# Bounding how many indirect row gathers the GpSimd queue keeps in flight in the embedding stage

A Trainium2 kernel in raw Bass, reviewed for correctness before it was run.

## The reference

~~~python
import numpy as np
import jax
import jax.numpy as jnp
def _softmax(x, axis=-1):
    return jax.nn.softmax(x, axis=axis)
def _gelu(x):
    return jax.nn.gelu(x, approximate=True)
def _silu(x):
    return jax.nn.silu(x)
def _sigmoid(x):
    return jax.nn.sigmoid(x)
def _layernorm(x, axis=-1, eps=1e-05):
    m = jnp.mean(x, axis=axis, keepdims=True)
    v = jnp.var(x, axis=axis, keepdims=True)
    return (x - m) / jnp.sqrt(v + eps)
def _scatter_add(tgt, idx, src, axis=0):
    return tgt.at[idx].add(src)
def _segment_sum(src, seg, n):
    return jax.ops.segment_sum(src, seg, n)
kernel_name = 'mk_dlrm_tower_d1_rec_r8_5889e6'
def setup_inputs(seed: int=0):
    np.random.seed(seed)
    _w = jnp.asarray
    def _rec_inputs():
        import jax
        import jax.numpy as jnp
        _tk = jax.random.key(seed)
        dense_ctx = jax.random.normal(jax.random.fold_in(_tk, 190), (512, 16), jnp.float32)
        ids = jnp.stack([jax.random.randint(jax.random.fold_in(_tk, 200 + f), (512,), 0, v, jnp.int32) for f, v in enumerate([1250, 1250, 12500, 1250, 12500, 1250, 12500, 1250, 1000, 12500, 125000, 1250, 1250, 12500, 12500, 125000, 1250, 1000, 1250, 125000, 1250, 1000, 1250, 12500, 1250, 1250, 1250, 1250, 1250, 1250, 1250, 1250])], axis=1)
        tbl_0 = 0.05 * jax.random.normal(jax.random.fold_in(_tk, 500 + 0), (1250, 64), jnp.float32)
        tbl_1 = 0.05 * jax.random.normal(jax.random.fold_in(_tk, 500 + 1), (1250, 64), jnp.float32)
        tbl_2 = 0.05 * jax.random.normal(jax.random.fold_in(_tk, 500 + 2), (12500, 64), jnp.float32)
        tbl_3 = 0.05 * jax.random.normal(jax.random.fold_in(_tk, 500 + 3), (1250, 64), jnp.float32)
        tbl_4 = 0.05 * jax.random.normal(jax.random.fold_in(_tk, 500 + 4), (12500, 64), jnp.float32)
        tbl_5 = 0.05 * jax.random.normal(jax.random.fold_in(_tk, 500 + 5), (1250, 64), jnp.float32)
        tbl_6 = 0.05 * jax.random.normal(jax.random.fold_in(_tk, 500 + 6), (12500, 64), jnp.float32)
        tbl_7 = 0.05 * jax.random.normal(jax.random.fold_in(_tk, 500 + 7), (1250, 64), jnp.float32)
        tbl_8 = 0.05 * jax.random.normal(jax.random.fold_in(_tk, 500 + 8), (1000, 64), jnp.float32)
        tbl_9 = 0.05 * jax.random.normal(jax.random.fold_in(_tk, 500 + 9), (12500, 64), jnp.float32)
        tbl_10 = 0.05 * jax.random.normal(jax.random.fold_in(_tk, 500 + 10), (125000, 64), jnp.float32)
        tbl_11 = 0.05 * jax.random.normal(jax.random.fold_in(_tk, 500 + 11), (1250, 64), jnp.float32)
        tbl_12 = 0.05 * jax.random.normal(jax.random.fold_in(_tk, 500 + 12), (1250, 64), jnp.float32)
        tbl_13 = 0.05 * jax.random.normal(jax.random.fold_in(_tk, 500 + 13), (12500, 64), jnp.float32)
        tbl_14 = 0.05 * jax.random.normal(jax.random.fold_in(_tk, 500 + 14), (12500, 64), jnp.float32)
        tbl_15 = 0.05 * jax.random.normal(jax.random.fold_in(_tk, 500 + 15), (125000, 64), jnp.float32)
        tbl_16 = 0.05 * jax.random.normal(jax.random.fold_in(_tk, 500 + 16), (1250, 64), jnp.float32)
        tbl_17 = 0.05 * jax.random.normal(jax.random.fold_in(_tk, 500 + 17), (1000, 64), jnp.float32)
        tbl_18 = 0.05 * jax.random.normal(jax.random.fold_in(_tk, 500 + 18), (1250, 64), jnp.float32)
        tbl_19 = 0.05 * jax.random.normal(jax.random.fold_in(_tk, 500 + 19), (125000, 64), jnp.float32)
        tbl_20 = 0.05 * jax.random.normal(jax.random.fold_in(_tk, 500 + 20), (1250, 64), jnp.float32)
        tbl_21 = 0.05 * jax.random.normal(jax.random.fold_in(_tk, 500 + 21), (1000, 64), jnp.float32)
        tbl_22 = 0.05 * jax.random.normal(jax.random.fold_in(_tk, 500 + 22), (1250, 64), jnp.float32)
        tbl_23 = 0.05 * jax.random.normal(jax.random.fold_in(_tk, 500 + 23), (12500, 64), jnp.float32)
        tbl_24 = 0.05 * jax.random.normal(jax.random.fold_in(_tk, 500 + 24), (1250, 64), jnp.float32)
        tbl_25 = 0.05 * jax.random.normal(jax.random.fold_in(_tk, 500 + 25), (1250, 64), jnp.float32)
        tbl_26 = 0.05 * jax.random.normal(jax.random.fold_in(_tk, 500 + 26), (1250, 64), jnp.float32)
        tbl_27 = 0.05 * jax.random.normal(jax.random.fold_in(_tk, 500 + 27), (1250, 64), jnp.float32)
        tbl_28 = 0.05 * jax.random.normal(jax.random.fold_in(_tk, 500 + 28), (1250, 64), jnp.float32)
        tbl_29 = 0.05 * jax.random.normal(jax.random.fold_in(_tk, 500 + 29), (1250, 64), jnp.float32)
        tbl_30 = 0.05 * jax.random.normal(jax.random.fold_in(_tk, 500 + 30), (1250, 64), jnp.float32)
        tbl_31 = 0.05 * jax.random.normal(jax.random.fold_in(_tk, 500 + 31), (1250, 64), jnp.float32)
        _rk = jax.random.fold_in(_tk, 7)
        W_top1 = 0.0606339 * jax.random.normal(jax.random.fold_in(_tk, 801), (272, 512), jnp.float32)
        W_top2 = 0.0441942 * jax.random.normal(jax.random.fold_in(_tk, 802), (512, 256), jnp.float32)
        W_top3 = 0.0625 * jax.random.normal(jax.random.fold_in(_tk, 803), (256, 1), jnp.float32)
        b_top1 = jnp.zeros((512,), jnp.float32)
        b_top2 = jnp.zeros((256,), jnp.float32)
        return (dense_ctx, ids, tbl_0, tbl_1, tbl_2, tbl_3, tbl_4, tbl_5, tbl_6, tbl_7, tbl_8, tbl_9, tbl_10, tbl_11, tbl_12, tbl_13, tbl_14, tbl_15, tbl_16, tbl_17, tbl_18, tbl_19, tbl_20, tbl_21, tbl_22, tbl_23, tbl_24, tbl_25, tbl_26, tbl_27, tbl_28, tbl_29, tbl_30, tbl_31, W_top1, b_top1, W_top2, b_top2, W_top3)
    dense_ctx, ids, tbl_0, tbl_1, tbl_2, tbl_3, tbl_4, tbl_5, tbl_6, tbl_7, tbl_8, tbl_9, tbl_10, tbl_11, tbl_12, tbl_13, tbl_14, tbl_15, tbl_16, tbl_17, tbl_18, tbl_19, tbl_20, tbl_21, tbl_22, tbl_23, tbl_24, tbl_25, tbl_26, tbl_27, tbl_28, tbl_29, tbl_30, tbl_31, W_top1, b_top1, W_top2, b_top2, W_top3 = _rec_inputs()
    def _L0_rec_setup():
        import jax, jax.numpy as jnp
        import numpy as np
        EMB_DIM = 64
        NUM_FIELDS = 32
        NUM_PAIRS = NUM_FIELDS * (NUM_FIELDS - 1) // 2
        D1 = 256
        BATCH = 256
        key = jax.random.key(seed)
        k1, k2, k3 = jax.random.split(key, 3)
        feat_emb = jax.random.normal(k1, (BATCH, NUM_FIELDS, EMB_DIM), dtype=jnp.float32)
        lim_k = float(np.sqrt(6.0 / (EMB_DIM + EMB_DIM)))
        kernel = jax.random.uniform(k2, (EMB_DIM, NUM_PAIRS, EMB_DIM), minval=-lim_k, maxval=lim_k, dtype=jnp.float32)
        lim_w = float(np.sqrt(6.0 / (NUM_PAIRS + D1)))
        W = jax.random.uniform(k3, (D1, NUM_PAIRS), minval=-lim_w, maxval=lim_w, dtype=jnp.float32)
        b = jnp.zeros((D1,), dtype=jnp.float32)
        return {'feat_emb': feat_emb, 'kernel': kernel, 'W': W, 'b': b}
    _L0_rec_all = _L0_rec_setup()
    _L0_rec_in = {k: v for k, v in _L0_rec_all.items() if k in ('kernel', 'W', 'b')}
    del _L0_rec_all
    return {'dense_ctx': dense_ctx, 'ids': ids, 'tbl_0': tbl_0, 'tbl_1': tbl_1, 'tbl_2': tbl_2, 'tbl_3': tbl_3, 'tbl_4': tbl_4, 'tbl_5': tbl_5, 'tbl_6': tbl_6, 'tbl_7': tbl_7, 'tbl_8': tbl_8, 'tbl_9': tbl_9, 'tbl_10': tbl_10, 'tbl_11': tbl_11, 'tbl_12': tbl_12, 'tbl_13': tbl_13, 'tbl_14': tbl_14, 'tbl_15': tbl_15, 'tbl_16': tbl_16, 'tbl_17': tbl_17, 'tbl_18': tbl_18, 'tbl_19': tbl_19, 'tbl_20': tbl_20, 'tbl_21': tbl_21, 'tbl_22': tbl_22, 'tbl_23': tbl_23, 'tbl_24': tbl_24, 'tbl_25': tbl_25, 'tbl_26': tbl_26, 'tbl_27': tbl_27, 'tbl_28': tbl_28, 'tbl_29': tbl_29, 'tbl_30': tbl_30, 'tbl_31': tbl_31, 'W_top1': W_top1, 'b_top1': b_top1, 'W_top2': W_top2, 'b_top2': b_top2, 'W_top3': W_top3, 'L0_rec_kernel': _L0_rec_in['kernel'], 'L0_rec_W': _L0_rec_in['W'], 'L0_rec_b': _L0_rec_in['b']}
def reference(dense_ctx, ids, tbl_0, tbl_1, tbl_2, tbl_3, tbl_4, tbl_5, tbl_6, tbl_7, tbl_8, tbl_9, tbl_10, tbl_11, tbl_12, tbl_13, tbl_14, tbl_15, tbl_16, tbl_17, tbl_18, tbl_19, tbl_20, tbl_21, tbl_22, tbl_23, tbl_24, tbl_25, tbl_26, tbl_27, tbl_28, tbl_29, tbl_30, tbl_31, W_top1, b_top1, W_top2, b_top2, W_top3, L0_rec_kernel, L0_rec_W, L0_rec_b):
    import jax
    import jax.numpy as jnp
    def _L0_rec_ref(feat_emb, kernel, W, b):
        import jax, jax.numpy as jnp
        import numpy as np
        EMB_DIM = 64
        NUM_FIELDS = 32
        NUM_PAIRS = NUM_FIELDS * (NUM_FIELDS - 1) // 2
        D1 = 256
        BATCH = 256
        num_fields = feat_emb.shape[1]
        rows, cols = np.triu_indices(num_fields, k=1)
        p = feat_emb[:, rows, :]
        q = feat_emb[:, cols, :]
        pij = jnp.einsum('bpe,dpe,bpd->bp', p, kernel, q)
        return pij @ W.T + b
    e = jnp.stack([tbl_0[ids[:, 0]], tbl_1[ids[:, 1]], tbl_2[ids[:, 2]], tbl_3[ids[:, 3]], tbl_4[ids[:, 4]], tbl_5[ids[:, 5]], tbl_6[ids[:, 6]], tbl_7[ids[:, 7]], tbl_8[ids[:, 8]], tbl_9[ids[:, 9]], tbl_10[ids[:, 10]], tbl_11[ids[:, 11]], tbl_12[ids[:, 12]], tbl_13[ids[:, 13]], tbl_14[ids[:, 14]], tbl_15[ids[:, 15]], tbl_16[ids[:, 16]], tbl_17[ids[:, 17]], tbl_18[ids[:, 18]], tbl_19[ids[:, 19]], tbl_20[ids[:, 20]], tbl_21[ids[:, 21]], tbl_22[ids[:, 22]], tbl_23[ids[:, 23]], tbl_24[ids[:, 24]], tbl_25[ids[:, 25]], tbl_26[ids[:, 26]], tbl_27[ids[:, 27]], tbl_28[ids[:, 28]], tbl_29[ids[:, 29]], tbl_30[ids[:, 30]], tbl_31[ids[:, 31]]], axis=1)
    z = _L0_rec_ref(e, L0_rec_kernel, L0_rec_W, L0_rec_b)
    z = z.reshape(z.shape[0], -1)
    h = jnp.concatenate([z, dense_ctx], axis=1)
    h = jnp.maximum(h @ W_top1 + b_top1, 0.0)
    h = jnp.maximum(h @ W_top2 + b_top2, 0.0)
    y = h @ W_top3
    return y
_drawn_inputs = setup_inputs
def setup_inputs(seed=0):
    import zlib
    import numpy as np
    out = dict(_drawn_inputs(seed))
    spreads = {'b_top1': (0.0, 0.1), 'b_top2': (0.0, 0.1), 'L0_rec_b': (0.0, 0.1)}
    factors = {'tbl_0': 3.544,
     'tbl_1': 3.084,
     'tbl_2': 3.098,
     'tbl_3': 3.146,
     'tbl_4': 3.324,
     'tbl_5': 3.166,
     'tbl_6': 3.274,
     'tbl_7': 3.158,
     'tbl_8': 3.543,
     'tbl_9': 3.114,
     'tbl_10': 3.307,
     'tbl_11': 3.13,
     'tbl_12': 3.101,
     'tbl_13': 3.432,
     'tbl_14': 3.234,
     'tbl_15': 3.398,
     'tbl_16': 3.589,
     'tbl_17': 3.242,
     'tbl_18': 3.342,
     'tbl_19': 3.062,
     'tbl_20': 3.251,
     'tbl_21': 3.523,
     'tbl_22': 3.643,
     'tbl_23': 2.97,
     'tbl_24': 3.563,
     'tbl_25': 3.021,
     'tbl_26': 3.108,
     'tbl_27': 3.375,
     'tbl_28': 3.229,
     'tbl_29': 3.384,
     'tbl_30': 3.373,
     'tbl_31': 3.405}
    for name, (base, spread) in spreads.items():
        noise = np.random.default_rng([zlib.crc32(name.encode()), seed]).standard_normal(out[name].shape)
        drawn = base * np.exp(spread * noise) if base else spread * noise
        out[name] = jnp.asarray(drawn.astype(out[name].dtype))
    for name, factor in factors.items():
        out[name] = (out[name] * factor).astype(out[name].dtype)
    return out
~~~

## The kernel before

This version passed the check below.

~~~python
from contextlib import ExitStack
import concourse.bass as bass
from concourse import mybir
F32 = mybir.dt.float32
U32 = mybir.dt.uint32
I32 = mybir.dt.int32
ALU = mybir.AluOpType
ACT = mybir.ActivationFunctionType
P = 128
BATCH = 512
FIELDS = 32
EMB = 64
D1 = 256
CTX = 16
H1, H2 = 512, 256
BT = BATCH // P
CHUNKS = FIELDS // 2
SET = 4
FIRST_FIELDS = [8, 17]
FIELD = FIRST_FIELDS + [f for f in range(FIELDS) if f not in FIRST_FIELDS]
V_ROWS = 125
PER = 8
RUN = 4
IOTA = 10
OH_RING = 8
GROUP = []
for c in range(CHUNKS):
    across = [(c, False, [[(i, 2 * c), (i, 2 * c + 1)] for i in (2 * a, 2 * a + 1)]) for a in range(c)]
    within = [(c, True, [[(2 * a + 1, 2 * a), (2 * a + 2, 2 * a + 3)] for a in (c - 3, c - 1)])] if c % SET == SET - 1 else []
    at = (1 - len(GROUP)) % RUN
    GROUP += across[:at] + within + across[at:]
GROUPS = len(GROUP)
NT = 2 * GROUPS
WITHIN = [g for g in range(GROUPS) if GROUP[g][1]]
FIRST_GROUP = [min(g for g in range(GROUPS) if GROUP[g][0] == c) if c else 0 for c in range(CHUNKS)]
BLOCK, BLOCK_OF = [], []
for g, (_, within, tiles) in enumerate(GROUP):
    BLOCK_OF.append(len(BLOCK))
    if within:
        BLOCK.append(((2 * g + 1, (1, ), tiles[1][1][0]), (2 * g, (0, ), tiles[0][0][0])))
        BLOCK.append(((2 * g, (1, ), tiles[0][1][0]), (2 * g + 1, (0, ), tiles[1][0][0])))
    else:
        BLOCK.append(((2 * g, (0, 1), tiles[0][0][0]), (2 * g + 1, (0, 1), tiles[1][0][0])))
BLOCKS = len(BLOCK)
KS = 8
SLICES = BLOCKS // KS
MATRICES = [BLOCK[s * KS + k][half] for s in range(SLICES) for half in range(2) for k in range(KS)]
NM = len(MATRICES)
FIRST_CHUNK = [min(GROUP[g][0] for g in range(GROUPS) if BLOCK_OF[g] >= s * KS) for s in range(SLICES)]
COLS = 4
SLOTS = 16
WINS = -(-NT // (COLS * SLOTS))
REDUCES = NT // COLS
CTX_ROWS = 96
K_EARLY = 4
T_RING = 3
PROD_RING = RUN + 2
G_RING = 8
LEAD = 3
def pair_index(i, j):
    return i * FIELDS - i * (i + 1) // 2 + (j - i - 1)
def reduced_after(g):
    return range(max(0, (g - RUN - 1) // 2), (g - 1) // 2) if g % RUN == 1 else range(0)
def plan():
    steps, chunks = [], 0
    for g in range(GROUPS):
        while chunks < CHUNKS and (chunks < 2 or g >= FIRST_GROUP[chunks] - min(LEAD, (chunks - 1) // 2)):
            steps.append(("fill", chunks))
            chunks += 1
        steps.append(("group", g))
    return steps
def build(nc, ids, ids_t, iota, pick, tables, kern, w_pairs, b_int, ctx_rows, w_ctx_rows, w1, b1, w2, b2, w3, ident, selector, out):
    steps = plan()
    with ExitStack() as ctx:
        def sb(name, shape, dt=F32):
            return ctx.enter_context(nc.sbuf_tensor(name, shape, dt))
        def sem(name):
            return ctx.enter_context(nc.semaphore(name))
        ids_sb = sb("ids_sb", [P, BT, FIELDS], U32)
        ids_bc = sb("ids_bc", [V_ROWS, 2, BATCH], I32)
        iota_sb = sb("iota_sb", list(iota.shape))
        table_sb = sb("table_sb", [V_ROWS, 2, PER, EMB])
        one_hot = sb("one_hot", [V_ROWS, OH_RING, BATCH])
        gathered = sb("gathered", [P, G_RING, BT, 2 * EMB])
        x_sb = sb("x_sb", [P, CHUNKS, BATCH])
        own_sb = sb("own_sb", [P, SET // 2, BATCH])
        k_sb = sb("k_sb", [P, BLOCKS, P])
        prod = sb("prod", [P, PROD_RING, 2, BATCH])
        pair_sums = sb("pair_sums", [P, WINS, BATCH])
        ident_sb = sb("ident_sb", [P, P])
        sel_sb = sb("sel_sb", [P, 2 * 32 - 2])
        w_pairs_sb = sb("w_pairs_sb", [P, WINS, D1])
        ctx_sb = sb("ctx_sb", [P, BATCH])
        w_ctx_sb = sb("w_ctx_sb", [P, H1])
        w1_sb = sb("w1_sb", [P, D1 // P, H1])
        w2_sb = sb("w2_sb", [P, H1 // P, H2])
        w3_sb = sb("w3_sb", [P, H2 // P])
        b_int_sb = sb("b_int_sb", [P, D1 // P])
        b1_sb = sb("b1_sb", [P, H1 // P])
        b2_sb = sb("b2_sb", [P, H2 // P])
        y_sb = sb("y_sb", [P, BT])
        z_sb = own_sb[:, 0:2]
        h1_sb = prod[:, 0:2].rearrange("p a b n -> p (a b) n")
        h2_sb = prod[:, 2]
        t_ps = ctx.enter_context(nc.psum_tensor("t_ps", [P, T_RING, 2, BATCH], F32))
        tp_ps = ctx.enter_context(nc.psum_tensor("tp_ps", [P, BATCH], F32))
        sum_ps = ctx.enter_context(nc.psum_tensor("sum_ps", [P, BATCH], F32))
        z_ps = [tp_ps[:], t_ps[:, (GROUPS - 3) % T_RING, 1, :]]
        y_ps = t_ps[:, (GROUPS - 3) % T_RING, 0, 0:BT]
        h1_ps = [t_ps[:, g % T_RING, h, :] for g in (GROUPS - 2, GROUPS - 1) for h in range(2)]
        h2_ps = [sum_ps[:], tp_ps[:]]
        ids_in = sem("ids_in")
        small_in = sem("small_in")
        ident_in = sem("ident_in")
        late_in = sem("late_in")
        k_in = [sem(f"k_in{s}") for s in range(SLICES)]
        rows_in = [sem(f"rows_in{r}") for r in range(G_RING)]
        one_hot_ready = sem("one_hot_ready")
        one_hot_used = sem("one_hot_used")
        filled = sem("filled")
        x_ready = sem("x_ready")
        t_ready = sem("t_ready")
        prod_ready = sem("prod_ready")
        prod_used = sem("prod_used")
        window_kept = sem("window_kept")
        z_done = sem("z_done")
        z_kept_a = sem("z_kept_a")
        z_kept_v = sem("z_kept_v")
        h1_done = sem("h1_done")
        h1_kept_a = sem("h1_kept_a")
        h1_kept_v = sem("h1_kept_v")
        h2_done = sem("h2_done")
        h2_kept_a = sem("h2_kept_a")
        h2_kept_v = sem("h2_kept_v")
        y_done = sem("y_done")
        y_kept = sem("y_kept")
        stored = sem("stored")
        block = ctx.enter_context(nc.Block())
        LATE = [(w_pairs_sb[:], w_pairs), (w1_sb[:], w1[0:D1].rearrange("(k p) n -> p k n", p=P)),
                (w2_sb[:], w2.rearrange("(k p) n -> p k n", p=P)), (ctx_sb[0:CTX_ROWS], ctx_rows),
                (ctx_sb[CTX_ROWS:CTX_ROWS + CTX], ctx_rows[0:CTX]), (w_ctx_sb[0:CTX_ROWS], w_ctx_rows),
                (w_ctx_sb[CTX_ROWS:CTX_ROWS + CTX], w_ctx_rows[0:CTX]),
                (w3_sb[:], w3), (b_int_sb[:], b_int), (b1_sb[:], b1), (b2_sb[:], b2)]
        n_late = 16 * len(LATE)
        @block.sync
        def _(sp):
            sp.dma_start(ids_sb[:], ids.bitcast(U32).rearrange("(t p) f -> p t f", p=P)).then_inc(ids_in, 16)
            sp.dma_start(ident_sb[:], ident).then_inc(ident_in, 16)
            sp.dma_start(sel_sb[:], selector).then_inc(ident_in, 16)
            for s in range(SLICES):
                if s == K_EARLY:
                    for dst, src in LATE:
                        sp.dma_start(dst, src).then_inc(late_in, 16)
                if s >= K_EARLY:
                    sp.wait_ge(filled, max(1, FIRST_CHUNK[s] - 3))
                for half in range(2):
                    n = (2 * s + half) * KS * P
                    sp.dma_start(k_sb[half * EMB:(half + 1) * EMB, KS * s:KS * (s + 1), :].rearrange("p g m -> p (g m)"),
                                 kern[:, n:n + KS * P]).then_inc(k_in[s], 16)
            sp.wait_ge(y_kept, 1)
            sp.dma_start(out.rearrange("(p t) a -> p (t a)", t=BT), y_sb[:]).then_inc(stored, 16)
            sp.wait_ge(stored, 16)
        @block.gpsimd
        def _(pool):
            pool.wait_ge(ids_in, 16)
            for n in range(CHUNKS - 1):
                if n >= G_RING:
                    pool.wait_ge(filled, n - G_RING + 2)
                for f in range(2):
                    field = FIELD[2 * (n + 1) + f]
                    for t in range(BT):
                        pool.indirect_dma_start(
                            gathered[:, n % G_RING, t, f * EMB:(f + 1) * EMB], None, tables[field],
                            bass.IndirectOffsetOnAxis(ap=ids_sb[:, t, field:field + 1], axis=0),
                        ).then_inc(rows_in[n % G_RING], 16)
        @block.tensor
        def _(pe):
            def pick_rows():
                for r in range(PER):
                    for f in range(2):
                        pe.wait_ge(one_hot_ready, 2 * r + f + 1)
                        mm = pe.matmul(tp_ps[f * EMB:(f + 1) * EMB, :], table_sb[:, f, r, :],
                                       one_hot[:, (2 * r + f) % OH_RING, :], start=(r == 0), stop=(r == PER - 1))
                        mm.then_inc(filled if 2 * r + f == 2 * PER - 1 else one_hot_used, 1)
            def turn(c):
                n = c - 1
                if n == 0:
                    pe.wait_ge(ident_in, 32)
                pe.wait_ge(x_ready, 2 * c)
                pe.wait_ge(rows_in[n % G_RING], 2 * BT * 16 * (n // G_RING + 1))
                for t in range(BT):
                    mm = pe.transpose(tp_ps[:, t * P:(t + 1) * P], gathered[:, n % G_RING, t], ident_sb[:])
                mm.then_inc(filled, 1)
            def products(g):
                c, within, tiles = GROUP[g]
                k = BLOCK_OF[g]
                for s in range(SLICES):
                    if k <= s * KS < k + 1 + within:
                        pe.wait_ge(k_in[s], 32)
                if g >= T_RING:
                    pe.wait_ge(prod_ready, g - T_RING + 1)
                if g == FIRST_GROUP[c]:
                    pe.wait_ge(x_ready, 2 * (c + 1))
                t = t_ps[:, g % T_RING]
                low, high = slice(0, EMB), slice(EMB, P)
                if not within:
                    a = tiles[0][0][0] // 2
                    pe.matmul(t[:, 0, :], k_sb[low, k, :], x_sb[low, a, :], start=True, stop=True)
                    pe.matmul(t[:, 1, :], k_sb[high, k, :], x_sb[high, a, :], start=True, stop=True).then_inc(t_ready, 1)
                    return
                a = c - SET + 1
                pe.matmul(t[low, 0, :], k_sb[high, k, low], x_sb[high, a, :], start=True, stop=True)
                pe.matmul(t[high, 1, :], k_sb[low, k, high], x_sb[low, a + 3, :], start=True, stop=True)
                for q in reduced_after(g):
                    reduce(q)
                pe.matmul(t[low, 1, :], k_sb[high, k + 1, low], x_sb[high, a + 2, :], start=True, stop=True)
                pe.matmul(t[high, 0, :], k_sb[low, k + 1, high], x_sb[low, a + 1, :], start=True,
                          stop=True).then_inc(t_ready, 1)
            def reduce(q):
                w, k = q // SLOTS, q % SLOTS
                pe.wait_ge(prod_ready, 2 * q + 2)
                if k == 0 and w >= 1:
                    pe.wait_ge(window_kept, w)
                for j in range(COLS):
                    t = COLS * q + j
                    mm = pe.matmul(sum_ps[32 * j:32 * j + 32, :], sel_sb[:, 30 - 2 * k:62 - 2 * k],
                                   prod[:, (t // 2) % PROD_RING, t % 2, :], start=(k == 0),
                                   stop=(k == SLOTS - 1 or q == REDUCES - 1), tile_position=(0, 32 * j))
                mm.then_inc(prod_used, 1)
            def z_of(m, wins):
                for w in wins:
                    mm = pe.matmul(z_ps[m], w_pairs_sb[:, w, m * P:(m + 1) * P], pair_sums[:, w, :],
                                   start=(w == 0), stop=(w == WINS - 1))
                return mm
            for kind, n in steps:
                if kind == "fill":
                    if n:
                        turn(n)
                    else:
                        pick_rows()
                else:
                    products(n)
                    for q in reduced_after(n) if n not in WITHIN else ():
                        reduce(q)
            pe.wait_ge(late_in, n_late)
            pe.wait_ge(window_kept, WINS - 1)
            z_of(0, range(WINS - 1))
            pe.wait_ge(prod_ready, GROUPS - 2)
            z_of(1, range(WINS - 1))
            for q in range(REDUCES - RUN // 2, REDUCES):
                reduce(q)
            for n in range(H1 // P):
                rows = slice(32 * n, 32 * n + CTX)
                pe.matmul(h1_ps[n], w_ctx_sb[rows, n * P:(n + 1) * P], ctx_sb[rows, :], start=True, stop=False)
            pe.wait_ge(window_kept, WINS)
            for m in range(2):
                z_of(m, [WINS - 1]).then_inc(z_done, 1)
            for m in range(2):
                pe.wait_ge((z_kept_a, z_kept_v)[m], 1)
                for n in range(H1 // P):
                    mm = pe.matmul(h1_ps[n], w1_sb[:, m, n * P:(n + 1) * P], z_sb[:, m, :], start=False, stop=(m == 1))
                    if m == 1:
                        mm.then_inc(h1_done, 1)
            for m in range(H1 // P):
                pe.wait_ge((h1_kept_a, h1_kept_v)[m % 2], m // 2 + 1)
                for n in range(H2 // P):
                    mm = pe.matmul(h2_ps[n], w2_sb[:, m, n * P:(n + 1) * P], h1_sb[:, m, :], start=(m == 0),
                                   stop=(m == H1 // P - 1))
                    if m == H1 // P - 1:
                        mm.then_inc(h2_done, 1)
            pe.wait_ge(h2_kept_a, 1)
            pe.wait_ge(h2_kept_v, 1)
            for t in range(BT):
                for m in range(H2 // P):
                    mm = pe.matmul(y_ps[:, t:t + 1], h2_sb[:, m, t::BT], w3_sb[:, m:m + 1], start=(m == 0),
                                   stop=(m == H2 // P - 1))
            mm.then_inc(y_done, 1)
        @block.scalar
        def _(act):
            for f in range(2):
                field = FIRST_FIELDS[f]
                act.dma_start(ids_bc[:, f, :], ids_t[field:field + 1, :].broadcast_to([V_ROWS, BATCH])).then_inc(small_in, 16)
                act.dma_start(table_sb[:, f].rearrange("p r e -> p (r e)"),
                              tables[field].rearrange("(p r) e -> p (r e)", r=PER)).then_inc(small_in, 16)
            act.dma_start(iota_sb[:], iota).then_inc(small_in, 16)
            def keep_window(w):
                act.wait_ge(prod_used, min(SLOTS * (w + 1), REDUCES))
                act.copy(pair_sums[:, w, :], sum_ps[:]).then_inc(window_kept, 1)
            for kind, n in steps:
                if kind == "fill":
                    act.wait_ge(filled, n + 1)
                    act.copy(x_sb[:, n, :], tp_ps[:]).then_inc(x_ready, 1)
                    rows = slice(n % 2 * EMB, (n % 2 + 1) * EMB)
                    if n >= SET and n % SET == 0:
                        act.wait_ge(prod_ready, WITHIN[n // SET - 1] + 1)
                    act.copy(own_sb[rows, n % SET // 2, :], tp_ps[rows, :]).then_inc(x_ready, 1)
                else:
                    for q in reduced_after(n):
                        if q % SLOTS == SLOTS - 1:
                            keep_window(q // SLOTS)
            keep_window(WINS - 1)
            act.wait_ge(late_in, n_late)
            act.wait_ge(z_done, 1)
            act.activation(z_sb[:, 0, :], z_ps[0], ACT.Identity, bias=b_int_sb[:, 0:1]).then_inc(z_kept_a, 1)
            for m in (0, 2):
                act.wait_ge(h1_done, m + 1)
                act.activation(h1_sb[:, m, :], h1_ps[m], ACT.Relu, bias=b1_sb[:, m:m + 1]).then_inc(h1_kept_a, 1)
            act.wait_ge(h2_done, 1)
            act.activation(h2_sb[:, 0, :], h2_ps[0], ACT.Relu, bias=b2_sb[:, 0:1]).then_inc(h2_kept_a, 1)
            act.wait_ge(y_done, 1)
            act.copy(y_sb[:], y_ps).then_inc(y_kept, 1)
        @block.vector
        def _(dve):
            dve.wait_ge(small_in, 80)
            for n in range(2 * PER):
                r, f = n // 2, n % 2
                if n >= OH_RING:
                    dve.wait_ge(one_hot_used, n - OH_RING + 1)
                dve.tensor_scalar(one_hot[:, n % OH_RING, :], ids_bc[:, f, :], iota_sb[:, IOTA + r:IOTA + r + 1], None,
                                  ALU.is_equal).then_inc(one_hot_ready, 1)
            for g in range(GROUPS):
                c, within, _ = GROUP[g]
                dve.wait_ge(t_ready, g + 1)
                if g >= PROD_RING:
                    dve.wait_ge(prod_used, (g - PROD_RING) // 2 + 1)
                if within:
                    dve.wait_ge(x_ready, 2 * (c + 1))
                    q = own_sb[:]
                else:
                    dve.wait_ge(x_ready, 2 * c + 1)
                    q = x_sb[:, c:c + 1, :].broadcast_to([P, 2, BATCH])
                dve.tensor_tensor(prod[:, g % PROD_RING], t_ps[:, g % T_RING], q, ALU.mult).then_inc(prod_ready, 1)
            dve.wait_ge(late_in, n_late)
            dve.wait_ge(z_done, 2)
            dve.tensor_scalar(z_sb[:, 1, :], z_ps[1], b_int_sb[:, 1:2], None, ALU.add).then_inc(z_kept_v, 1)
            for m in (1, 3):
                dve.wait_ge(h1_done, m + 1)
                dve.tensor_scalar(h1_sb[:, m, :], h1_ps[m], b1_sb[:, m:m + 1], 0.0, ALU.add, ALU.max).then_inc(h1_kept_v, 1)
            dve.wait_ge(h2_done, 2)
            dve.tensor_scalar(h2_sb[:, 1, :], h2_ps[1], b2_sb[:, 1:2], 0.0, ALU.add, ALU.max).then_inc(h2_kept_v, 1)
def kernel(**inputs):
    import numpy as np
    import concourse.bacc as bacc
    from concourse.bass_utils import run_bass_kernel_spmd
    kern = np.asarray(inputs["L0_rec_kernel"])
    w = np.asarray(inputs["L0_rec_W"])
    matrices = np.zeros((EMB, NM, 2, EMB), kern.dtype)
    for m, (t, halves, i) in enumerate(MATRICES):
        for h in halves:
            _, j = GROUP[t // 2][2][t % 2][h]
            a, b = FIELD[i], FIELD[j]
            pair = pair_index(min(a, b), max(a, b))
            matrices[:, m, h, :] = kern[:, pair, :].T if a < b else kern[:, pair, :]
    w_pairs = np.zeros((P, WINS, D1), w.dtype)
    for t in range(NT):
        for h in range(2):
            a, b = sorted(FIELD[i] for i in GROUP[t // 2][2][t % 2][h])
            q, k = t // COLS, t // COLS % SLOTS
            w_pairs[32 * (t % COLS) + 2 * k + h, q // SLOTS, :] = w[:, pair_index(a, b)]
    def three_times(rows):
        out = np.zeros((CTX_ROWS, rows.shape[1]), rows.dtype)
        for k in range(3):
            out[32 * k:32 * k + CTX] = rows
        return out
    selector = np.zeros((P, 62), np.float32)
    selector[0:EMB, 30] = 1
    selector[EMB:P, 31] = 1
    row_numbers = [np.arange(V_ROWS)[:, None] * per + np.arange(per) for per in (10, 8)]
    pick = np.zeros((P, 3 * EMB), np.float32)
    pick[np.arange(P), EMB + np.arange(P) % EMB] = 1
    arrays = {
        "ids_t": np.asarray(inputs["ids"]).T,
        "iota": np.concatenate(row_numbers, axis=1).astype(np.float32),
        "pick": pick,
        "ids": np.asarray(inputs["ids"]),
        **{f"tbl_{f}": np.asarray(inputs[f"tbl_{f}"]) for f in range(FIELDS)},
        "kern": matrices.reshape(EMB, NM * P),
        "w_pairs": w_pairs,
        "b_int": np.asarray(inputs["L0_rec_b"]).reshape(-1, P).T,
        "ctx_rows": three_times(np.asarray(inputs["dense_ctx"]).T),
        "w_ctx_rows": three_times(np.asarray(inputs["W_top1"])[D1:]),
        "w1": np.asarray(inputs["W_top1"]),
        "b1": np.asarray(inputs["b_top1"]).reshape(-1, P).T,
        "w2": np.asarray(inputs["W_top2"]),
        "b2": np.asarray(inputs["b_top2"]).reshape(-1, P).T,
        "w3": np.asarray(inputs["W_top3"]).reshape(-1, P).T,
        "ident": np.eye(P, dtype=np.float32),
        "selector": selector,
    }
    nc = bacc.Bacc("TRN2", target_bir_lowering=False, num_devices=1)
    arrays = {f"in_{name}": np.ascontiguousarray(a) for name, a in arrays.items()}
    aps = {name[3:]: nc.dram_tensor(name, a.shape, mybir.dt.from_np(a.dtype), kind="ExternalInput").ap()
           for name, a in arrays.items()}
    tables = [aps.pop(f"tbl_{f}") for f in range(FIELDS)]
    out = nc.dram_tensor("out_y", (BATCH, 1), F32, kind="ExternalOutput").ap()
    build(nc, tables=tables, out=out, **aps)
    return run_bass_kernel_spmd(nc, [arrays], core_ids=[0]).results[0]["out_y"]
~~~

## The change

The GpSimd block fetches embedding rows for 30 of the 32 fields with 120 indirect DMAs, eight per chunk, into an eight-slot ring. The change limits the number outstanding to `FLIGHT = 4`: before issuing gather `k`, the queue waits for gather `k - FLIGHT` through the ring slot's existing `rows_in` semaphore. This paces descriptor generation and gather traffic against the kernel-matrix loads. The gathers, their destinations and the PE's consumption of them stay as they were.

~~~diff
--- before.py
+++ after.py
@@ -56,8 +56,9 @@
 T_RING = 3
 PROD_RING = RUN + 2
 G_RING = 8
 LEAD = 3
+FLIGHT = 4
 def pair_index(i, j):
     return i * FIELDS - i * (i + 1) // 2 + (j - i - 1)
 def reduced_after(g):
     return range(max(0, (g - RUN - 1) // 2), (g - 1) // 2) if g % RUN == 1 else range(0)
@@ -161,15 +162,21 @@
             sp.dma_start(out.rearrange("(p t) a -> p (t a)", t=BT), y_sb[:]).then_inc(stored, 16)
             sp.wait_ge(stored, 16)
         @block.gpsimd
         def _(pool):
+            def landed(k):
+                n = k // (2 * BT)
+                pool.wait_ge(rows_in[n % G_RING], 16 * (n // G_RING * 2 * BT + k % (2 * BT) + 1))
             pool.wait_ge(ids_in, 16)
             for n in range(CHUNKS - 1):
                 if n >= G_RING:
                     pool.wait_ge(filled, n - G_RING + 2)
                 for f in range(2):
                     field = FIELD[2 * (n + 1) + f]
                     for t in range(BT):
+                        k = (2 * n + f) * BT + t
+                        if k >= FLIGHT:
+                            landed(k - FLIGHT)
                         pool.indirect_dma_start(
                             gathered[:, n % G_RING, t, f * EMB:(f + 1) * EMB], None, tables[field],
                             bass.IndirectOffsetOnAxis(ap=ids_sb[:, t, field:field + 1], axis=0),
                         ).then_inc(rows_in[n % G_RING], 16)
~~~

## The check

The check is the build for the chip, then a run in the instruction-level simulator with its race detector on. The run must end, and the outputs must be finite and agree with the reference within bounds. The ways it can end:

A. it passes
B. a data race: two accesses to the same memory (SBUF, PSUM or DRAM) that nothing orders, a PSUM bank conflict among them
C. a semaphore race: a wait that different increments can meet, or an increment or clear that is not ordered with a wait and can change what the wait sees
D. deadlock or hang: instructions wait on each other for ever, whether the build finds the cycle, the simulator stops, or the run times out
E. NaN or inf turns up in an output or on the way
F. wrong values: finite, but they differ from the reference by more than the check allows
G. a read of memory that was never written or still holds another tile's data, or an access out of bounds
H. the build refuses the kernel: no space, an operand or instruction that the hardware rules do not allow, or a check of the builder such as low-precision accumulation
I. the chip stops the program with an error

## The review, before the run

Only the GpSimd block changes. The tensor, scalar, vector and sync programs, all operands and all layouts are those of the version that passed.

**Counts in `landed`.** `k = (2 * n + f) * BT + t` runs from 0 to 119, with eight gathers per chunk. `landed(k)` recovers the chunk as `k // 8` and waits for `16 * (n // G_RING * 8 + k % 8 + 1)`.
- At `k = 4` the wait is `rows_in[0] >= 16`, with 64 already issued.
- At `k = 11` it is `rows_in[0] >= 128`, with all eight of chunk 0 issued.
- At `k = 64`, the first gather of chunk 8, it is `rows_in[7] >= 80`.
- At `k = 68` it is `rows_in[0] >= 144`, which is 128 from chunk 0 plus 16.

The arithmetic is right. Every wait asks for no more than gathers already issued, so it cannot deadlock.

**Ring reuse.** `pool.wait_ge(filled, n - G_RING + 2)` still guards it. For `n = 8` it needs `filled >= 2`, which is the end of `turn(1)`, the reader of slot 0. The PE makes progress without chunk 8, so no new cycle forms between Pool and PE.

**Data read by the PE.** `turn` waits for `2 * BT * 16 * (n // G_RING + 1)`, the full total of all gathers issued on that semaphore so far. Increments for chunk `n + 8` cannot come before that wait passes, because of `filled`. So the gathered bytes are ordered before the transpose, and values are unchanged.

**Meaning of the partial waits.** This place deserves the least trust. Gathers 0 to 3 are issued with nothing between them, and all four increment `rows_in[0]`. The queue then waits for 16.

Any one of the four can supply that 16, or a mix of their per-engine increments. At `k = 5` the wait is for 32 with gathers 0 to 4 issued, so again several sets of increments can meet it. The same holds within every chunk, for seven of its eight thresholds. Only the eighth (128, or 256 on the second trip) is a full total.

The Trainium skill's page "DMA: Bandwidth & Descriptors" states that a DMA's 16 counts come from engines finishing independently. It adds that with two DMAs in flight on one semaphore, a wait for the earlier one's share can be filled by the later one. It also says that sharing a queue does not order completions. So `landed(k - FLIGHT)` does not prove that this gather landed.

Every other DMA wait in the kernel avoids this by waiting for a full total: `ids_in` 16, `ident_in` 32, `k_in[s]` 32 with one semaphore per slice, `small_in` 80, `late_in` `n_late`, `stored` 16, and `rows_in` per ring slot in multiples of 128. The new waits are the first DMA waits below the total outstanding on their semaphore.

No data depends on the ambiguous waits, so a memory race or wrong numbers should not follow. A detector that checks semaphores themselves would still object at the first such wait, `rows_in[0] >= 16`. The escape is a detector that treats gathers of one GpSimd queue as completing in order; nothing in the code establishes that order.

**Other places checked.**
- `one_hot_ready`, `filled`, `x_ready`, `t_ready`, `prod_ready` and `prod_used` are untouched. Each is incremented by one engine in program order.
- PSUM banks and accumulation flags are untouched.
- SBUF space is unchanged, and the only new instructions are semaphore waits on Pool.
- Gather destinations are disjoint, with separate `t` and `f` slices in each slot.
- Numerics are unchanged.

A four-deep throttle may slow the gathers, but it cannot stop them.

Chances: A 0.24, B 0.02, C 0.70, D 0.02, E 0.00, F 0.01, G 0.00, H 0.01, I 0.00.

Forecast: C.

## The result

The version failed with a semaphore race.

~~~text
SemaphoreRace: Pool (I-130) waits for semaphore $120 rows_in0 >= 16, which can be met by Pool (I-118) (incremented it to 16) and also by Pool (I-127) (incremented it to 64): on hardware the wait may pass after either.
~~~

## The repair

A later version passed the same check. Against the failing version:

~~~diff
--- before.py
+++ after.py
@@ -115,7 +115,7 @@
         ident_in = sem("ident_in")
         late_in = sem("late_in")
         k_in = [sem(f"k_in{s}") for s in range(SLICES)]
-        rows_in = [sem(f"rows_in{r}") for r in range(G_RING)]
+        rows_in = [sem(f"rows_in{r}") for r in range(FLIGHT)]
         one_hot_ready = sem("one_hot_ready")
         one_hot_used = sem("one_hot_used")
         filled = sem("filled")
@@ -163,9 +163,6 @@
             sp.wait_ge(stored, 16)
         @block.gpsimd
         def _(pool):
-            def landed(k):
-                n = k // (2 * BT)
-                pool.wait_ge(rows_in[n % G_RING], 16 * (n // G_RING * 2 * BT + k % (2 * BT) + 1))
             pool.wait_ge(ids_in, 16)
             for n in range(CHUNKS - 1):
                 if n >= G_RING:
@@ -175,11 +172,11 @@
                     for t in range(BT):
                         k = (2 * n + f) * BT + t
                         if k >= FLIGHT:
-                            landed(k - FLIGHT)
+                            pool.wait_ge(rows_in[k % FLIGHT], 16 * (k // FLIGHT))
                         pool.indirect_dma_start(
                             gathered[:, n % G_RING, t, f * EMB:(f + 1) * EMB], None, tables[field],
                             bass.IndirectOffsetOnAxis(ap=ids_sb[:, t, field:field + 1], axis=0),
-                        ).then_inc(rows_in[n % G_RING], 16)
+                        ).then_inc(rows_in[k % FLIGHT], 16)
         @block.tensor
         def _(pe):
             def pick_rows():
@@ -194,7 +191,8 @@
                 if n == 0:
                     pe.wait_ge(ident_in, 32)
                 pe.wait_ge(x_ready, 2 * c)
-                pe.wait_ge(rows_in[n % G_RING], 2 * BT * 16 * (n // G_RING + 1))
+                for rows in rows_in:
+                    pe.wait_ge(rows, 16 * (n + 1) * 2 * BT // FLIGHT)
                 for t in range(BT):
                     mm = pe.transpose(tp_ps[:, t * P:(t + 1) * P], gathered[:, n % G_RING, t], ident_sb[:])
                 mm.then_inc(filled, 1)
~~~

## Which parts matter

Each of these was run through the same check:

- the repair without its part at lines 166 to 168 (from `def landed(k):`) of the failing version: passed the check
- only the part of the repair at lines 118 to 118 (from `rows_in = [sem(f"rows_in{r}") for r in range(G_RING)]`) of the failing version: was refused by the build ("IndexError: list index out of range /   line 403, in kernel: build(nc, tables=tables, out=out, **aps) /   line 164, in build: @block.gpsimd")
- only the part of the repair at lines 182 to 182 (from `).then_inc(rows_in[n % G_RING], 16)`) of the failing version: deadlocked ("DeadlockException: Deadlock detected! / simulate(): machine quiescent with 25 timeline(s) still parked — deadlock: /   core 0 I-138: parked on SemWait { wait: SyncWait { sync_type: semaphore, id: 120, ant_name: Some("rows_in0"), wait_mode: sem_ge_imm, wait_value: Some(48), wait_reg: None }, receive_overhead_ns: 8 }")
- the repair without its part at lines 118 to 118 (from `rows_in = [sem(f"rows_in{r}") for r in range(G_RING)]`) of the failing version: deadlocked ("DeadlockException: Deadlock detected! / simulate(): machine quiescent with 17 timeline(s) still parked — deadlock: /   core 0 I-1609: parked on SemWait { wait: SyncWait { sync_type: semaphore, id: 130, ant_name: Some("filled"), wait_mode: sem_ge_imm, wait_value: Some(2), wait_reg: None }, receive_overhead_ns: 8 }")
- the repair without its part at lines 182 to 182 (from `).then_inc(rows_in[n % G_RING], 16)`) of the failing version: was refused by the build ("IndexError: list index out of range /   line 401, in kernel: build(nc, tables=tables, out=out, **aps) /   line 164, in build: @block.gpsimd")
- the repair without its part at lines 197 to 197 (from `pe.wait_ge(rows_in[n % G_RING], 2 * BT * 16 * (n // G_RING + 1))`) of the failing version: was refused by the build ("IndexError: list index out of range /   line 400, in kernel: build(nc, tables=tables, out=out, **aps) /   line 180, in build: @block.tensor")

## Why

The fault lies in what the new waits count. `landed` makes the Pool queue wait with `pool.wait_ge(rows_in[n % G_RING], 16 * (n // G_RING * 2 * BT + k % (2 * BT) + 1))`. All eight gathers of a chunk add 16 to that one semaphore through `.then_inc(rows_in[n % G_RING], 16)`.

With `FLIGHT = 4`, gathers 0 to 3 are issued with no wait between them. They can bring `rows_in0` to 64. Before gather 4 the queue runs `landed(0)`, which asks for `rows_in0 >= 16`, and this is the only wait in the program for that value on that semaphore. Any one of the four gathers, or a mix of their counts, can supply the 16.

The tool names exactly this: "waits for semaphore $120 rows_in0 >= 16", met by an instruction that "incremented it to 16" and by one that "incremented it to 64". The value 64 is the fourth increment of 16. So the wait does not identify the gather it was written for. Over a full chunk, seven of the eight thresholds are below the total already issued. Only the eighth, 128 or 256, is a full total.

The repair gives each in-flight position its own semaphore: `rows_in` gets `FLIGHT` entries, and gather `k` increments `rows_in[k % FLIGHT]`. Before issuing gather `k` the queue runs `pool.wait_ge(rows_in[k % FLIGHT], 16 * (k // FLIGHT))`. Exactly `k // FLIGHT` gathers have used that semaphore by then, so the threshold is the full total and one set of increments is left to meet it.

The PE's wait becomes a loop over the four semaphores for `16 * (n + 1) * 2 * BT // FLIGHT`, which is 32 per chunk. A later gather on the same semaphore is issued only after that value is reached, so this wait is unambiguous too. This is a cure, because the wait now proves that gather `k - FLIGHT` landed.

The runs of parts show which lines go together.
- Leaving the `def landed(k):` lines in place still passed. Their deletion is tidying.
- Line 118 alone fails with an IndexError, because `n % G_RING` reaches 4 in a list of four.
- Line 182 alone deadlocks. The wait before gather 6 is `rows_in0 >= 48`. By then only gathers 0 and 4 have raised `rows_in0`, to 32. The next that would, gather 8, comes later in the same Pool queue, so the queue waits for itself.
- The repair without line 118 leaves eight semaphores. The PE's loop reaches `rows_in[4]`, which no gather increments, so `turn(1)` never raises `filled` to 2. The tool shows a waiter parked on that value.
- Without line 182 or without line 197, an index runs past the list of four.

The last two runs show only that the lines must change together, since the build stops before any race could be seen. The replaced `landed(k - FLIGHT)` call is not shown alone (not run). The version before the change, with no throttle, also passed.

## On a chip

The gathered data would stay correct, because the PE still waits for the full 128 (or 256) on the slot's semaphore before it reads, so the harm is that the limit of four can be exceeded. The page "DMA: Bandwidth & Descriptors" says a DMA's 16 counts come from engines finishing independently, and that a later DMA can fill an earlier one's share of a shared semaphore. That the data is safe rests on the code, and nothing was run on a chip.

## The review in hindsight

The review named the class and the first wait the tool reported. The deciding step was: "Gathers 0 to 3 are issued with nothing between them, and all four increment `rows_in[0]`. The queue then waits for 16." It also saw that the other DMA waits ask for full totals, which set the new ones apart. It kept the data question separate from the semaphore question, and so did not drift into forecasting a memory race or wrong values.

One small slip does not touch the result. "The same holds within every chunk, for seven of its eight thresholds" is not true of the last chunk. `landed` reaches only gather 115, so chunk 14 (gathers 112 to 119) has four waits, all partial, and `landed` never waits for its full total.

## What to carry to other kernels

When a change adds a wait below the total already issued on a semaphore that several DMAs share, check which DMAs could supply that value. If more than one is in flight, the wait does not show that a particular one landed. To bound what is in flight, use one semaphore per in-flight position, so that each wait is for everything issued on it so far. Then move the declaration, the increments and every consumer's wait together: runs that changed only some of them were refused or deadlocked.
